# PSUM bank assignment and the matching semaphore waits for the expert hidden and output matmuls of both feed-forward layers

A Trainium2 kernel in raw Bass, reviewed for correctness before it was run.

## The reference

~~~python
import numpy as np
import jax
import jax.numpy as jnp
def _softmax(x, axis=-1):
    return jax.nn.softmax(x, axis=axis)
def _gelu(x):
    return jax.nn.gelu(x, approximate=True)
def _silu(x):
    return jax.nn.silu(x)
def _sigmoid(x):
    return jax.nn.sigmoid(x)
def _layernorm(x, axis=-1, eps=1e-05):
    m = jnp.mean(x, axis=axis, keepdims=True)
    v = jnp.var(x, axis=axis, keepdims=True)
    return (x - m) / jnp.sqrt(v + eps)
def _scatter_add(tgt, idx, src, axis=0):
    return tgt.at[idx].add(src)
def _segment_sum(src, seg, n):
    return jax.ops.segment_sum(src, seg, n)
kernel_name = 'mk_xattn_ffn_d2_seqx_r8_e43553'
def setup_inputs(seed: int=0):
    np.random.seed(seed)
    _w = jnp.asarray
    def _rec_inputs():
        import jax
        import jax.numpy as jnp
        _rk = jax.random.key(seed)
        x = 7.22e-05 + 1 * jax.random.normal(jax.random.fold_in(_rk, 1), (2, 256, 128), jnp.float32)
        _lenS = 256 - jax.random.randint(jax.random.fold_in(_rk, 7), (2,), 0, max(1, 256 // 4) + 1, jnp.int32)
        _lenS2 = 512 - jax.random.randint(jax.random.fold_in(_rk, 8), (2,), 0, max(1, 512 // 4) + 1, jnp.int32)
        _ctx_1024P = jax.random.normal(jax.random.fold_in(_rk, 11), (2, 16, 128), jnp.float32)
        _ctx_1024c = jax.random.dirichlet(jax.random.fold_in(_rk, 511), 0.3 * jnp.ones((16,), jnp.float32), (2, 512))
        _ctx_1024t = jnp.einsum('bsk,bkd->bsd', _ctx_1024c, _ctx_1024P)
        _ctx_1024t = _ctx_1024t * jax.lax.rsqrt(jnp.mean(jnp.square(_ctx_1024t)) + 1e-12) * 0.953939
        ctx_1024 = 4.13588e-05 + 0.999923 * (_ctx_1024t + 0.3 * jax.random.normal(jax.random.fold_in(_rk, 611), (2, 512, 128), jnp.float32))
        return (x, ctx_1024)
    x, ctx_1024 = _rec_inputs()
    def _L0_xattn_setup():
        import jax, jax.numpy as jnp
        import numpy as np
        D_MODEL = 128
        NUM_HEADS = 16
        D_K = D_MODEL // NUM_HEADS
        def _split_heads(x):
            B, S, _ = x.shape
            return x.reshape(B, S, NUM_HEADS, D_K).transpose(0, 2, 1, 3)
        key = jax.random.key(seed)
        ks = jax.random.split(key, 11)
        B, S = (4, 256)
        scale = 1.0 / np.sqrt(D_MODEL)
        inp = {'query': jax.random.normal(ks[0], (B, S, D_MODEL), jnp.float32), 'key': jax.random.normal(ks[1], (B, S, D_MODEL), jnp.float32), 'value': jax.random.normal(ks[2], (B, S, D_MODEL), jnp.float32), 'Wq': jax.random.normal(ks[3], (D_MODEL, D_MODEL), jnp.float32) * scale, 'bq': jnp.zeros((D_MODEL,), jnp.float32), 'Wk': jax.random.normal(ks[4], (D_MODEL, D_MODEL), jnp.float32) * scale, 'bk': jnp.zeros((D_MODEL,), jnp.float32), 'Wv': jax.random.normal(ks[5], (D_MODEL, D_MODEL), jnp.float32) * scale, 'bv': jnp.zeros((D_MODEL,), jnp.float32), 'Wo': jax.random.normal(ks[6], (D_MODEL, D_MODEL), jnp.float32) * scale, 'bo': jnp.zeros((D_MODEL,), jnp.float32)}
        return inp
    _L0_xattn_all = _L0_xattn_setup()
    _L0_xattn_in = {k: v for k, v in _L0_xattn_all.items() if k in ('Wq', 'bq', 'Wk', 'bk', 'Wv', 'bv', 'Wo', 'bo')}
    del _L0_xattn_all
    def _L0_ffn_setup():
        import jax, jax.numpy as jnp
        import numpy as np
        E, D, F, GATE_DIM = (8, 128, 512, 16)
        B, T = (2, 256)
        key = jax.random.key(seed)
        ks = jax.random.split(key, 7)
        s = 0.02
        return {'hidden_states': jax.random.normal(ks[0], (B, T, D), dtype=jnp.float32), 'w_red': jax.random.normal(ks[1], (D, GATE_DIM), dtype=jnp.float32) * s, 'wg': jax.random.normal(ks[2], (E, GATE_DIM), dtype=jnp.float32), 'w1': jax.random.normal(ks[3], (E, D, F), dtype=jnp.float32) * s, 'b1': jax.random.normal(ks[4], (E, F), dtype=jnp.float32) * s, 'w2': jax.random.normal(ks[5], (E, F, D), dtype=jnp.float32) * s, 'b2': jax.random.normal(ks[6], (E, D), dtype=jnp.float32) * s}
    _L0_ffn_all = _L0_ffn_setup()
    _L0_ffn_in = {k: v for k, v in _L0_ffn_all.items() if k in ('w_red', 'wg', 'w1', 'b1', 'w2', 'b2')}
    del _L0_ffn_all
    def _L1_xattn_setup():
        import jax, jax.numpy as jnp
        import numpy as np
        EMBED_DIM = 128
        Q_HEADS = 16
        KV_HEADS = 8
        HEAD_DIM = EMBED_DIM // Q_HEADS
        KV_EMBED = HEAD_DIM * KV_HEADS
        GROUPS = Q_HEADS // KV_HEADS
        LN_EPS = 1e-05
        RMS_EPS = 1e-06
        def _rms_norm(x):
            return x * jax.lax.rsqrt(jnp.mean(jnp.square(x), axis=-1, keepdims=True) + RMS_EPS)
        def _act_quant(x):
            scale = 127.0 / jnp.maximum(jnp.max(jnp.abs(x), axis=-1, keepdims=True), 1e-05)
            return jnp.clip(jnp.round(x * scale), -128.0, 127.0) / scale
        def _weight_quant(w):
            scale = 1.0 / jnp.maximum(jnp.mean(jnp.abs(w)), 1e-05)
            return jnp.clip(jnp.round(w * scale), -1.0, 1.0) / scale
        def _ste(a, q):
            return a + jax.lax.stop_gradient(q - a)
        def bit_linear(x, w):
            xn = _rms_norm(x)
            xq = _ste(xn, _act_quant(xn))
            wq = _ste(w, _weight_quant(w))
            return jnp.einsum('bni,oi->bno', xq, wq)
        key = jax.random.key(seed)
        ks = jax.random.split(key, 6)
        B, N, S, D = (16, 128, 32, EMBED_DIM)
        s = D ** (-0.5)
        return {'x': jax.random.normal(ks[0], (B, N, D), jnp.float32), 'y': jax.random.normal(ks[1], (B, S, D), jnp.float32), 'wq': jax.random.normal(ks[2], (D, D), jnp.float32) * s, 'wk': jax.random.normal(ks[3], (KV_EMBED, D), jnp.float32) * s, 'wv': jax.random.normal(ks[4], (KV_EMBED, D), jnp.float32) * s, 'wo': jax.random.normal(ks[5], (D, D), jnp.float32) * s, 'ln_gamma': jnp.ones((D,), jnp.float32), 'ln_beta': jnp.zeros((D,), jnp.float32)}
    _L1_xattn_all = _L1_xattn_setup()
    _L1_xattn_in = {k: v for k, v in _L1_xattn_all.items() if k in ('wq', 'wk', 'wv', 'wo', 'ln_gamma', 'ln_beta')}
    del _L1_xattn_all
    def _L1_ffn_setup():
        import jax, jax.numpy as jnp
        import numpy as np
        B, L, D = (2, 256, 128)
        E = 15
        H = D * 1
        K = 3
        T = 1.0
        key = jax.random.key(seed)
        ks = jax.random.split(key, 12)
        s = 0.02
        return {'x': jax.random.normal(ks[0], (B, L, D), dtype=jnp.float32), 'router_W': jax.random.normal(ks[1], (D, E), dtype=jnp.float32) * s, 'router_b': jnp.zeros((E,), dtype=jnp.float32), 'sW1': jax.random.normal(ks[2], (D, H), dtype=jnp.float32) * s, 'sb1': jnp.zeros((H,), dtype=jnp.float32), 'sW2': jax.random.normal(ks[3], (H, D), dtype=jnp.float32) * s, 'sb2': jnp.zeros((D,), dtype=jnp.float32), 'eW1': jax.random.normal(ks[4], (E, D, H), dtype=jnp.float32) * s, 'eb1': jnp.zeros((E, H), dtype=jnp.float32), 'eW2': jax.random.normal(ks[5], (E, H, D), dtype=jnp.float32) * s, 'eb2': jnp.zeros((E, D), dtype=jnp.float32)}
    _L1_ffn_all = _L1_ffn_setup()
    _L1_ffn_in = {k: v for k, v in _L1_ffn_all.items() if k in ('router_W', 'router_b', 'sW1', 'sb1', 'sW2', 'sb2', 'eW1', 'eb1', 'eW2', 'eb2')}
    del _L1_ffn_all
    return {'x': x, 'ctx_1024': ctx_1024, 'L0_xattn_Wq': _L0_xattn_in['Wq'], 'L0_xattn_bq': _L0_xattn_in['bq'], 'L0_xattn_Wk': _L0_xattn_in['Wk'], 'L0_xattn_bk': _L0_xattn_in['bk'], 'L0_xattn_Wv': _L0_xattn_in['Wv'], 'L0_xattn_bv': _L0_xattn_in['bv'], 'L0_xattn_Wo': _L0_xattn_in['Wo'], 'L0_xattn_bo': _L0_xattn_in['bo'], 'L0_ffn_w_red': _L0_ffn_in['w_red'], 'L0_ffn_wg': _L0_ffn_in['wg'], 'L0_ffn_w1': _L0_ffn_in['w1'], 'L0_ffn_b1': _L0_ffn_in['b1'], 'L0_ffn_w2': _L0_ffn_in['w2'], 'L0_ffn_b2': _L0_ffn_in['b2'], 'L1_xattn_wq': _L1_xattn_in['wq'], 'L1_xattn_wk': _L1_xattn_in['wk'], 'L1_xattn_wv': _L1_xattn_in['wv'], 'L1_xattn_wo': _L1_xattn_in['wo'], 'L1_xattn_ln_gamma': _L1_xattn_in['ln_gamma'], 'L1_xattn_ln_beta': _L1_xattn_in['ln_beta'], 'L1_ffn_router_W': _L1_ffn_in['router_W'], 'L1_ffn_router_b': _L1_ffn_in['router_b'], 'L1_ffn_sW1': _L1_ffn_in['sW1'], 'L1_ffn_sb1': _L1_ffn_in['sb1'], 'L1_ffn_sW2': _L1_ffn_in['sW2'], 'L1_ffn_sb2': _L1_ffn_in['sb2'], 'L1_ffn_eW1': _L1_ffn_in['eW1'], 'L1_ffn_eb1': _L1_ffn_in['eb1'], 'L1_ffn_eW2': _L1_ffn_in['eW2'], 'L1_ffn_eb2': _L1_ffn_in['eb2']}
def reference(x, ctx_1024, L0_xattn_Wq, L0_xattn_bq, L0_xattn_Wk, L0_xattn_bk, L0_xattn_Wv, L0_xattn_bv, L0_xattn_Wo, L0_xattn_bo, L0_ffn_w_red, L0_ffn_wg, L0_ffn_w1, L0_ffn_b1, L0_ffn_w2, L0_ffn_b2, L1_xattn_wq, L1_xattn_wk, L1_xattn_wv, L1_xattn_wo, L1_xattn_ln_gamma, L1_xattn_ln_beta, L1_ffn_router_W, L1_ffn_router_b, L1_ffn_sW1, L1_ffn_sb1, L1_ffn_sW2, L1_ffn_sb2, L1_ffn_eW1, L1_ffn_eb1, L1_ffn_eW2, L1_ffn_eb2):
    import jax
    import jax.numpy as jnp
    def _L0_xattn_ref(query, key, value, Wq, bq, Wk, bk, Wv, bv, Wo, bo):
        import jax, jax.numpy as jnp
        import numpy as np
        D_MODEL = 128
        NUM_HEADS = 16
        D_K = D_MODEL // NUM_HEADS
        def _split_heads(x):
            B, S, _ = x.shape
            return x.reshape(B, S, NUM_HEADS, D_K).transpose(0, 2, 1, 3)
        q = _split_heads(query @ Wq.T + bq)
        k = _split_heads(key @ Wk.T + bk)
        v = _split_heads(value @ Wv.T + bv)
        scores = jnp.einsum('bhqd,bhkd->bhqk', q, k) / jnp.sqrt(jnp.float32(D_K))
        attn = jax.nn.softmax(scores, axis=-1)
        out = jnp.einsum('bhqk,bhkd->bhqd', attn, v)
        B, H, Sq, dk = out.shape
        out = out.transpose(0, 2, 1, 3).reshape(B, Sq, D_MODEL)
        return out @ Wo.T + bo
    def _L0_ffn_ref(hidden_states, w_red, wg, w1, b1, w2, b2):
        import jax, jax.numpy as jnp
        import numpy as np
        E, D, F, GATE_DIM = (8, 128, 512, 16)
        B, T = (2, 256)
        b, t, c = hidden_states.shape
        x = hidden_states.reshape(-1, c)
        red = x @ w_red
        wg_n = wg / jnp.maximum(jnp.linalg.norm(wg, axis=1, keepdims=True), 0.0001)
        logits = red @ wg_n.T
        gates = jax.nn.softmax(logits, axis=1)
        idx = jnp.argmax(gates, axis=1)
        scores = jnp.take_along_axis(gates, idx[:, None], axis=1)
        h = jax.nn.gelu(jnp.einsum('td,edf->etf', x, w1) + b1[:, None, :], approximate=False)
        y = jnp.einsum('etf,efd->etd', h, w2) + b2[:, None, :]
        out = jnp.take_along_axis(y, idx[None, :, None], axis=0)[0]
        out = out * scores
        return out.reshape(b, t, c)
    def _L1_xattn_ref(x, y, wq, wk, wv, wo, ln_gamma, ln_beta):
        import jax, jax.numpy as jnp
        import numpy as np
        EMBED_DIM = 128
        Q_HEADS = 16
        KV_HEADS = 8
        HEAD_DIM = EMBED_DIM // Q_HEADS
        KV_EMBED = HEAD_DIM * KV_HEADS
        GROUPS = Q_HEADS // KV_HEADS
        LN_EPS = 1e-05
        RMS_EPS = 1e-06
        def _rms_norm(x):
            return x * jax.lax.rsqrt(jnp.mean(jnp.square(x), axis=-1, keepdims=True) + RMS_EPS)
        def _act_quant(x):
            scale = 127.0 / jnp.maximum(jnp.max(jnp.abs(x), axis=-1, keepdims=True), 1e-05)
            return jnp.clip(jnp.round(x * scale), -128.0, 127.0) / scale
        def _weight_quant(w):
            scale = 1.0 / jnp.maximum(jnp.mean(jnp.abs(w)), 1e-05)
            return jnp.clip(jnp.round(w * scale), -1.0, 1.0) / scale
        def _ste(a, q):
            return a + jax.lax.stop_gradient(q - a)
        def bit_linear(x, w):
            xn = _rms_norm(x)
            xq = _ste(xn, _act_quant(xn))
            wq = _ste(w, _weight_quant(w))
            return jnp.einsum('bni,oi->bno', xq, wq)
        B, N, D = x.shape
        S = y.shape[1]
        q = bit_linear(x, wq).reshape(B, N, Q_HEADS, HEAD_DIM)
        k = bit_linear(y, wk).reshape(B, S, KV_HEADS, HEAD_DIM)
        v = bit_linear(y, wv).reshape(B, S, KV_HEADS, HEAD_DIM)
        q = jnp.transpose(q, (0, 2, 1, 3)) / HEAD_DIM ** 0.5
        q = q.reshape(B, KV_HEADS, GROUPS, N, HEAD_DIM)
        k = jnp.transpose(k, (0, 2, 1, 3))
        v = jnp.transpose(v, (0, 2, 1, 3))
        scores = jnp.einsum('bhgnd,bhsd->bhgns', q, k)
        attn = jax.nn.softmax(scores, axis=-1)
        out = jnp.einsum('bhgns,bhsd->bhgnd', attn, v)
        out = jnp.transpose(out, (0, 3, 1, 2, 4)).reshape(B, N, D)
        mu = jnp.mean(out, axis=-1, keepdims=True)
        var = jnp.mean(jnp.square(out - mu), axis=-1, keepdims=True)
        out = (out - mu) * jax.lax.rsqrt(var + LN_EPS) * ln_gamma + ln_beta
        return bit_linear(out, wo)
    def _L1_ffn_ref(x, router_W, router_b, sW1, sb1, sW2, sb2, eW1, eb1, eW2, eb2):
        import jax, jax.numpy as jnp
        import numpy as np
        B, L, D = (2, 256, 128)
        E = 15
        H = D * 1
        K = 3
        T = 1.0
        b, l, d = x.shape
        n = b * l
        xt = x.reshape(n, d)
        shared = jax.nn.relu(xt @ sW1 + sb1) @ sW2 + sb2
        logits = xt @ router_W + router_b
        probs = jax.nn.softmax(logits / T, axis=-1)
        top_p, top_i = jax.lax.top_k(probs, K)
        cw = jnp.zeros((n, E), dtype=probs.dtype)
        cw = cw.at[jnp.arange(n)[:, None], top_i].set(top_p)
        h = jax.nn.relu(jnp.einsum('nd,edh->neh', xt, eW1) + eb1)
        ye = jnp.einsum('neh,ehd->ned', h, eW2) + eb2
        routed = jnp.einsum('ned,ne->nd', ye, cw)
        return (shared + routed).reshape(b, l, d)
    x = x + _L0_xattn_ref(_layernorm(x, axis=-1), ctx_1024, ctx_1024, L0_xattn_Wq, L0_xattn_bq, L0_xattn_Wk, L0_xattn_bk, L0_xattn_Wv, L0_xattn_bv, L0_xattn_Wo, L0_xattn_bo)
    x = x + _L0_ffn_ref(_layernorm(x, axis=-1), L0_ffn_w_red, L0_ffn_wg, L0_ffn_w1, L0_ffn_b1, L0_ffn_w2, L0_ffn_b2)
    x = x + _L1_xattn_ref(_layernorm(x, axis=-1), ctx_1024, L1_xattn_wq, L1_xattn_wk, L1_xattn_wv, L1_xattn_wo, L1_xattn_ln_gamma, L1_xattn_ln_beta)
    x = x + _L1_ffn_ref(_layernorm(x, axis=-1), L1_ffn_router_W, L1_ffn_router_b, L1_ffn_sW1, L1_ffn_sb1, L1_ffn_sW2, L1_ffn_sb2, L1_ffn_eW1, L1_ffn_eb1, L1_ffn_eW2, L1_ffn_eb2)
    return x
_drawn_inputs = setup_inputs
def setup_inputs(seed=0):
    import zlib
    import numpy as np
    out = dict(_drawn_inputs(seed))
    spreads = {'L0_xattn_bq': (0.0, 0.391),
     'L0_xattn_bk': (0.0, 2.0),
     'L0_xattn_bv': (0.0, 0.1),
     'L0_xattn_bo': (0.0, 0.1),
     'L1_xattn_ln_gamma': (1.0, 0.2),
     'L1_xattn_ln_beta': (0.0, 0.1),
     'L1_ffn_router_b': (0.0, 0.8),
     'L1_ffn_sb1': (0.0, 0.76),
     'L1_ffn_sb2': (0.0, 0.1),
     'L1_ffn_eb1': (0.0, 0.8),
     'L1_ffn_eb2': (0.0, 0.654)}
    factors = {'L0_ffn_w_red': 7.814,
     'L0_ffn_wg': 7.742,
     'L0_ffn_w1': 7.882,
     'L0_ffn_b1': 8.0,
     'L0_ffn_w2': 7.842,
     'L0_ffn_b2': 8.0,
     'L1_ffn_router_W': 4.9,
     'L1_ffn_eW1': 8.0,
     'L1_ffn_eW2': 8.0,
     'L1_ffn_sW1': 5.062}
    for name, (base, spread) in spreads.items():
        noise = np.random.default_rng([zlib.crc32(name.encode()), seed]).standard_normal(out[name].shape)
        drawn = base * np.exp(spread * noise) if base else spread * noise
        out[name] = jnp.asarray(drawn.astype(out[name].dtype))
    for name, factor in factors.items():
        out[name] = (out[name] * factor).astype(out[name].dtype)
    return out
~~~

## The kernel before

This version failed with a data race:

~~~text
PsumBankConflict: PSUM bank conflict (core 0): PE WRITE(MB) and the earlier DVE READ(MB) both use PSUM bank 5, partitions 0-31, and nothing orders them: the earlier instruction is DVE instruction #179 and engine PE is only synchronized with DVE instructions through #178. Two engines may not access one 2048-byte PSUM bank within the same 32-partition quadrant at the same time, reads included and whether or not their bytes overlap (here partitions 0-127 on DVE and 0-127 on PE): the bank is one single-ported RAM per partition and the hardware does not arbitrate. On trn2 the NEFF runs to completion and NRT reports TRAINIUM_NC_ERROR_TYPE_PSUM_COLLISION (NRT_EXEC_COMPLETED_WITH_ERR, code 1004), a colliding read can return corrupted data and a colliding Activation or DVE write is mostly dropped; measured for every pairing of a PE write, an Activation read or write and a DVE read or write in one block, clean across quadrants and across banks. Order the two with a semaphore wait, or put them on different banks. (neuron-cc's scheduler fences such pairs, in a pass concourse does not run; Tile serializes the accesses to each PSUM bank.)
[cut]
~~~

Parts that the change does not touch are left out, as marked.

~~~python
from contextlib import ExitStack
import numpy as np
import concourse.bass as bass
from concourse import mybir
F32 = mybir.dt.float32
BF16 = mybir.dt.bfloat16
U32 = mybir.dt.uint32
ALU = mybir.AluOpType
ACT = mybir.ActivationFunctionType
AX = mybir.AxisListType.X
P = 128
D = 128
B = 2
R = 2
NQ = R * P
NK = 512
KT = NK // P
H = 16
DH = D // H
NG = H // 4
E0, F0, GD = 8, 512, 16
FC = F0 // P
E1 = 15
TOP = 3
QSCALE = float(1.0 / np.sqrt(DH))
LN_EPS = 1e-5
MAGIC = 1.5 * 2.0 ** 23
TWO_ONES = float(np.array([0x3F803F80], np.uint32).view(np.float32)[0])
LOWEST = -3.0e38
MARK = 3.0e38
K_PART = (0, 1, 2, 0, 1, 0)
Q_PART = (0, 0, 0, 1, 1, 2)
K_RUNS = ((0, 3, 0, True), (3, 2, 0, True), (5, 1, 0, True))
Q_RUNS = ((0, 3, 0, False), (3, 2, 1, False), (5, 1, 2, False))
SHIFT_ROW = 8 * len(K_PART)
def value_head(layer, s):
    a, p = divmod(s, 8)
    return 2 * p + a if layer == 0 else 2 * (p // 2) + a
def key_group(layer, s):
    return s % 8 if layer == 0 else (s % 8) // 2
def build_schedule():
    steps = []
    def attention(layer, first, last, extra):
        g0, g1 = 8 * layer, 8 * layer + 8
        for g in range(first, last):
# ... lines 46 to 86 left out
    })
    def experts0(b, extra):
        for e in range(-1, E0):
            for q in range(2):
# ... lines 91 to 133 left out
    })
    def experts1(b, extra):
        for e in range(-2, E1 + 1):
            if e + 2 <= E1:
# ... lines 138 to 156 left out
SCHEDULE = build_schedule()
X_FILLS = {
# ... lines 159 to 165 left out
X_COUNT = {}
# ... lines 167 to 171 left out
ORDER = {}
for _s in SCHEDULE:
    ORDER.setdefault(_s[0], []).append(_s)
def nth(*step):
    return ORDER[step[0]].index(step) + 1
def transformer(nc, x, ctx, Wq, bq, Wk, bk, Wv, bv, Wo, bo, w_red, wg, w1, b1, w2, b2, wq1, wk1, wv1, wo1,
                gamma, beta, rW, rb, sW1, sb1, sW2, sb2, eW1, eb1, eW2, eb2, out):
    with ExitStack() as stack:
        def sb(name, shape, dt=F32):
            return stack.enter_context(nc.sbuf_tensor(name, shape, dt))
        def sem(name):
            return stack.enter_context(nc.semaphore(name))
# ... lines 184 to 236 left out
        K = [sb("K0", [P, B, 8, NK], BF16), sb("K1", [P, B, 4, NK], BF16)]
        Q = [sb(f"Q{n}", [P, B, H, NQ], BF16) for n in range(2)]
        V = [sb("V0", [P, B, KT, H, 32]), sb("V1", [P, B, KT, 8, 32])]
# ... lines 240 to 243 left out
        rsum = sb("rsum", [P, R, H])
        hid = prob[:, :, 0, :, :]
        hid1 = prob[:, 0, 0, :, :]
        w1s = sb("w1s", [P, E0, F0])
        w2s = sb("w2s", [P, E0, FC, D])
        b1r = sb("b1r", [E0 * FC, P])
        b1T = sb("b1T", [P, E0 * FC])
# ... lines 251 to 260 left out
        top0 = sb("top0", [P, R, 8])
        oh0 = sb("oh0", [P, B, R, E0])
        ntop0 = sb("ntop0", [P, B, R])
        lgk0 = sb("lgk0", [P, B, R, E0])
# ... lines 265 to 268 left out
        place = K[0][:, :, :, :].rearrange("p b g k -> p (b g k)").bitcast(F32)
        e1w, e2w = (place[:, n * (E1 + 1) * D:(n + 1) * (E1 + 1) * D].rearrange("p (e d) -> p e d", d=D) for n in range(2))
        e1r = sb("e1r", [E1 + 1, D])
        e1T = sb("e1T", [P, E1 + 1])
        e2r = sb("e2r", [E1 + 1, D])
        rWs = sb("rWs", [P, E1])
# ... lines 275 to 277 left out
        top1 = sb("top1", [P, R, 8])
        sel1 = sb("sel1", [P, R, E1])
        ntop1 = sb("ntop1", [P, R])
        ge1 = sb("ge1", [P, R, E1])
        gsum1 = sb("gsum1", [P, R])
        rsum1 = sb("rsum1", [P, R])
        cw = sb("cw", [P, B, R, E1 + 1])
        cwT = sb("cwT", [E1 + 1, NQ])
        k_dram = [[nc.dram_tensor(f"k_dram{n}{b}", [6, 2, 64 // (n + 1), NK], BF16, kind="Internal").ap() for b in range(B)]
                  for n in range(2)]
        q_dram = [[nc.dram_tensor(f"q_dram{n}{b}", [6, 2, 64, NQ], BF16, kind="Internal").ap() for b in range(B)]
                  for n in range(2)]
        SA = [stack.enter_context(nc.psum_tensor(f"SA{n}", [P, 512], F32)) for n in range(2)]
        SB = [stack.enter_context(nc.psum_tensor(f"SB{n}", [P, 512], F32)) for n in range(2)]
        OB = stack.enter_context(nc.psum_tensor("OB", [P, 512], F32))
        MB = stack.enter_context(nc.psum_tensor("MB", [P, 512], F32))
        X = [stack.enter_context(nc.psum_tensor(f"X{n}", [P, 512], F32)) for n in range(2)]
        YB = [OB, MB]
        HB = [SB[0], SB[1], SA[0], SA[1]]
        in_x, in_ctx, in_w0, in_bias0 = [sem("in_x0"), sem("in_x1")], [sem("in_ctx0"), sem("in_ctx1")], sem("in_w0"), sem("in_bias0")
        in_bo, in_gb, in_w1n = sem("in_bo"), sem("in_gb"), sem("in_w1n")
        in_route, in_f0, in_f1 = sem("in_route"), sem("in_f0"), sem("in_f1")
        s_ident, s_const, s_pfill, s_vfill = sem("s_ident"), sem("s_const"), sem("s_pfill"), sem("s_vfill")
        x_full = [sem("x0_full"), sem("x1_full")]
        x_read = [sem("x0_read"), sem("x1_read")]
        s_sa_full, s_sa_max = sem("s_sa_full"), sem("s_sa_max")
        s_mb_full, s_mb_read, s_shift = sem("s_mb_full"), sem("s_mb_read"), sem("s_shift")
        s_sb_full, s_exp = sem("s_sb_full"), sem("s_exp")
        s_ob_full, s_ob_read = sem("s_ob_full"), sem("s_ob_read")
        s_kp, s_qp = sem("s_kp"), sem("s_qp")
        s_kwr = [[sem(f"s_kwr{n}{b}") for b in range(B)] for n in range(2)]
        s_qwr = [[sem(f"s_qwr{n}{b}") for b in range(B)] for n in range(2)]
        s_kst = [[sem(f"s_kst{n}{b}") for b in range(B)] for n in range(2)]
        s_qst = [[sem(f"s_qst{n}{b}") for b in range(B)] for n in range(2)]
        s_stats, s_rstd, s_norm, s_sq, s_rms, s_quant = (sem("s_stats"), sem("s_rstd"), sem("s_norm"), sem("s_sq"),
                                                         sem("s_rms"), sem("s_quant"))
        s_xres, s_bqs = sem("s_xres"), sem("s_bqs")
        s_csq, s_cstat, s_cq = sem("s_csq"), sem("s_cstat"), sem("s_cq")
        s_wabs, s_walpha, s_wtern = sem("s_wabs"), sem("s_walpha"), sem("s_wtern")
        s_wgsq, s_wgnorm, s_wgn = sem("s_wgsq"), sem("s_wgnorm"), sem("s_wgn")
        s_pick, s_gate, s_cw = sem("s_pick"), sem("s_gate"), sem("s_cw")
        s_h0_full, s_h0, s_y0_full, s_y0 = sem("s_h0_full"), sem("s_h0"), sem("s_y0_full"), sem("s_y0")
        s_h1_full, s_h1, s_y1_full, s_y1 = sem("s_h1_full"), sem("s_h1"), sem("s_y1_full"), sem("s_y1")
        s_end0 = sem("s_end0")
        s_stored = sem("s_stored")
        s_v, s_p = sem("s_v"), sem("s_p")
        GQ = 8 * 2
        stage_in = {"q0": xin, "f0": x1, "q1": x2, "o1": att, "f1": x3}
        def fill_view(t):
            return t.rearrange("p g k -> p (g k)").bitcast(F32)
        def xread(bank, *step):
            return x_read[bank], X_COUNT[bank, step]
        def y_place(n, r):
            return YB[r][:, (n % 4) * D:(n % 4 + 1) * D]
        def split_group(g):
            return g // 8, g % 8 // NG, g % NG
        block = stack.enter_context(nc.Block())
        @block.sync
        def _(sp):
            sp.dma_start(xin[:, 0, :, :], x[0].rearrange("(r p) d -> p r d", p=P)).then_inc(in_x[0], 16)
            for b in range(B):
                sp.dma_start(cx[:, b * KT:(b + 1) * KT, :], ctx[b].rearrange("(k p) d -> p k d", p=P)).then_inc(in_ctx[b], 16)
                if b == 0:
                    sp.dma_start(xin[:, 1, :, :], x[1].rearrange("(r p) d -> p r d", p=P)).then_inc(in_x[1], 16)
            def stack_rows(parts, runs, dram, dst, written, done):
                rows, _, cols = parts.shape
                for j, m, part, rising in runs:
                    src = parts[:, part:part + m, :] if rising else parts[:, part:part + 1, :].broadcast_to([rows, m, cols])
                    sp.dma_start(dram[j:j + m].rearrange("m a r c -> (a r) m c"), src).then_inc(written, 16)
                sp.wait_ge(written, 16 * len(runs))
                for a in range(2):
                    sp.dma_start(dst(a)[64 * a:64 * a + SHIFT_ROW].rearrange("r s c -> r (s c)"),
                                 dram[:, a].rearrange("j (d s) c -> j d (s c)", d=DH)).then_inc(done, 16)
            for step in SCHEDULE:
# ... lines 352 to 374 left out
                elif step == ("hidden0", 0, 0, 0):
                    sp.wait_ge(s_sb_full, 8 * 8)
                    sp.dma_start(e1w[:, 0:E1, :], eW1.rearrange("e d h -> d e h")).then_inc(in_f1, 16)
                    sp.dma_start(e1w[:, E1, :], sW1).then_inc(in_f1, 16)
                    sp.dma_start(e2w[:, 0:E1, :], eW2.rearrange("e h d -> h e d")).then_inc(in_f1, 16)
                    sp.dma_start(e2w[:, E1, :], sW2).then_inc(in_f1, 16)
                elif kind == "store":
                    b = step[1]
                    sp.wait_ge(s_y1, (b + 1) * (E1 + 1) * R)
                    sp.dma_start(out[b].rearrange("(r p) d -> p r d", p=P), acc[:, b, :, :]).then_inc(s_stored, 16)
            sp.wait_ge(s_stored, 16 * B)
        @block.gpsimd
        def _(pool):
            count = [0]
            def then(ins):
                count[0] += 1
                ins.then_inc(s_p, 1)
# ... lines 392 to 397 left out
            pool.wait_ge(s_vfill, 2)
            pool.dma_start(bias3[:, 0:1], bq.rearrange("(p a d) -> a d p", p=8, a=2), allow_slow_non_contiguous=True).then_inc(in_bias0, 16)
            pool.dma_start(bias3[:, 1:2], bk.rearrange("(p a d) -> a d p", p=8, a=2), allow_slow_non_contiguous=True).then_inc(in_bias0, 16)
            pool.dma_start(bias3[:, 2:3], bv.rearrange("(p o) -> p o", o=1)).then_inc(in_bias0, 16)
            pool.dma_start(bo_b[:, :], bo.rearrange("(o d) -> o d", o=1).broadcast_to([P, D])).then_inc(in_bo, 16)
            for step in SCHEDULE:
                kind = step[0]
                if kind == "stats":
# ... lines 406 to 408 left out
                    pool.tensor_tensor(rstd[:, :], vareps[:, :], expo[:, 0:R], ALU.pow).then_inc(s_rstd, 1)
                elif kind == "norm" and step[1] in ("q1", "o1"):
                    pool.wait_ge(s_sq, NORMQ.index(step) + 1)
                    then(pool.tensor_scalar(ms[:, :], sumsq[:, :], 1.0 / D, 1e-6, ALU.mult, ALU.add))
                    pool.tensor_tensor(rms[:, :], ms[:, :], expo[:, 0:R], ALU.pow).then_inc(s_rms, 1)
                elif kind == "kproj" and step == ("kproj", 0, 0):
                    pool.memset(V[0][:, 0].rearrange("p k h c -> p (k h c)"), 1.0).then_inc(s_pfill, 1)
                    pool.memset(fill_view(K[0][:, 1]), TWO_ONES).then_inc(s_pfill, 1)
# ... lines 417 to 458 left out
        def _(act):
            for n, w in enumerate((Wk, Wq, Wv, Wo)):
                act.dma_start(w0n[:, n, :], w).then_inc(in_w0, 16)
            for step in SCHEDULE:
# ... lines 463 to 496 left out
                elif kind == "kproj":
# ... lines 498 to 504 left out
                    if n == 0:
                        act.activation(kf[:, :], X[0][:, :], ACT.Identity, bias=bias3[:, 1:2]).then_inc(x_read[0], 1)
                    else:
                        act.activation(kf[0:rows, :], X[0][0:rows, :], ACT.Copy).then_inc(x_read[0], 1)
                elif kind == "qproj":
# ... lines 510 to 513 left out
                    if n == 0:
                        act.wait_ge(s_bqs, 1)
                        act.activation(qf[:, :], X[1][:, 0:NQ], ACT.Identity, bias=bqs[:, :], scale=QSCALE).then_inc(x_read[1], 1)
                    else:
                        act.activation(qf[:, :], X[1][:, 0:NQ], ACT.Copy, scale=QSCALE).then_inc(x_read[1], 1)
# ... lines 519 to 526 left out
                elif kind == "max_rows":
                    g = step[1]
                    act.wait_ge(s_mb_full, g + 1)
                    if g >= 2:
                        act.wait_ge(s_shift, 16 * (g - 1))
                    act.activation(nm[:, g % 2, :], MB[0:4, 0:NQ], ACT.Copy).then_inc(s_mb_read, 1)
                elif kind == "exp":
                    _, g, i = step
                    if i == 0 and g >= 2:
                        act.wait_ge(s_ob_full, g - 1)
                    if i == 0 and g in (8, 9):
                        act.wait_ge(s_y0_full, B * E0 * R)
                    for u in range(2):
                        n = 8 * g + 2 * i + u
                        act.wait_ge(s_sb_full, n + 1)
                        act.activation(prob[:, g % 2, i, 2 * u:2 * u + 2, :].rearrange("p k q -> p (k q)"), SB[u][:, :],
                                       ACT.Exp).then_inc(s_exp, 1)
                elif kind == "values" and step[2] == KT - 1:
                    g = step[1]
                    act.wait_ge(s_ob_full, g + 1)
                    if g % NG == 0 and g:
                        n, b, _ = split_group(g - 1)
                        act.wait_ge(x_full[1], X_COUNT[1, ("out_turn", n, b)])
                    act.activation(oT[:, g % NG, :], OB[:, 0:NQ], ACT.Copy).then_inc(s_ob_read, 1)
                elif kind == "gate_exp0":
                    b = step[1]
                    act.wait_ge(s_gate, LOGITS0[b])
                    for r in range(R):
                        act.activation(ge0[:, b, r, :], lgk0[:, b, r, :], ACT.Exp, bias=ntop0[:, b, r:r + 1],
                                       accum_out=gsum0[:, b, r:r + 1]).then_inc(s_pick, 1)
                elif kind == "logits1":
                    b = step[1]
                    act.wait_ge(s_gate, LOGITS1[b])
                    for r in range(R):
                        act.activation(ge1[:, r, :], lg1[:, r, 0:E1], ACT.Exp, bias=ntop1[:, r:r + 1],
                                       accum_out=gsum1[:, r:r + 1]).then_inc(s_pick, 1)
                elif kind == "hidden0":
                    _, b, e, q = step
                    if b == 0 and e < 2 and q == 0:
                        act.wait_ge(s_ob_full, 8)
                    if (b, e, q) == (0, 0, 0):
                        act.wait_ge(*xread(0, "bias_turn"))
                    n = b * E0 + e
                    if n >= 2:
                        act.wait_ge(s_y0_full, R * (n - 1))
                    act.wait_ge(s_h0_full, 2 * n + q + 1)
                    for c in range(2 * q, 2 * q + 2):
                        last = act.activation(hid[:, n % 2, c, :], SB[q][:, (c % 2) * NQ:(c % 2 + 1) * NQ], ACT.Gelu,
                                              bias=b1T[:, e * FC + c:e * FC + c + 1])
                    last.then_inc(s_h0, 1)
                elif kind == "hidden1":
                    _, b, e = step
                    n = b * (E1 + 1) + e
                    if n == 0:
                        act.wait_ge(s_ob_full, GQ)
                    if n >= 4:
                        act.wait_ge(s_y1_full, R * (n - 3))
                    act.wait_ge(s_h1_full, n + 1)
                    act.activation(hid1[:, n % 4, :], HB[n % 4][:, 0:NQ], ACT.Relu, bias=e1T[:, e:e + 1]).then_inc(s_h1, 1)
        @block.vector
        def _(dve):
            count = [0]
            def then(ins):
                count[0] += 1
                ins.then_inc(s_v, 1)
                dve.wait_ge(s_v, count[0])
            def split(full, rest, parts, done):
                then(dve.tensor_copy(parts[:, 0, :], full))
                then(dve.tensor_tensor(rest, full, parts[:, 0, :], ALU.subtract))
                then(dve.tensor_copy(parts[:, 1, :], rest))
                dve.tensor_tensor(parts[:, 2, :], rest, parts[:, 1, :], ALU.subtract).then_inc(done, 1)
            dve.memset(fill_view(K[0][:, 0]), TWO_ONES).then_inc(s_const, 1)
            dve.memset(ones[:, :], 1.0).then_inc(s_const, 1)
            then(dve.memset(halves[:, :], 0.0))
            for a in range(2):
                last = dve.memset(halves[64 * a:64 * a + 64, 64 * a:64 * a + 64], 1.0)
            last.then_inc(s_const, 1)
# ... lines 604 to 608 left out
            last.then_inc(s_const, 1)
            dve.memset(cw[:, :, :, E1:E1 + 1], 1.0).then_inc(s_const, 1)
            for step in SCHEDULE:
                kind = step[0]
# ... lines 613 to 637 left out
                elif kind == "norm":
# ... lines 639 to 659 left out
                    last.then_inc(s_sq, 1)
                    then(dve.tensor_reduce(amax[:, :], hn[:, b, :, :], AX, ALU.max, apply_absolute_value=True))
                elif kind == "quant":
                    _, stage, b = step
# ... lines 664 to 675 left out
                elif kind == "turn":
                    _, stage, b = step
                    dve.wait_ge(x_full[0], X_COUNT[0, step])
                    dve.tensor_copy(hT[:, b, :], X[0][:, 0:NQ]).then_inc(x_read[0], 1)
                elif kind == "kproj":
                    _, n, b = step
# ... lines 682 to 694 left out
                elif kind == "scores":
                    _, g, i = step
                    for r in range(R):
# ... lines 698 to 700 left out
                        dve.wait_ge(s_sa_full, n + 1)
                        dve.tensor_reduce(mx[:, g % 2, r, i:i + 1], SA[r][:, :], AX, ALU.max).then_inc(s_sa_max, 1)
                elif kind == "bias_turn":
                    dve.wait_ge(x_full[0], X_COUNT[0, step])
                    dve.tensor_copy(b1T[:, :], X[0][:, 0:E0 * FC])
                    dve.tensor_copy(e1T[:, :], X[0][:, 64:64 + E1 + 1]).then_inc(x_read[0], 1)
                    dve.wait_ge(in_route, 16 * 9)
                    dve.tensor_tensor_reduce(wgsq[:, :], wgn[:, :], wgn[:, :], 1.0, 0.0, ALU.mult, ALU.add,
                                             wgs[:, 0:1]).then_inc(s_wgsq, 1)
                elif kind == "ctx_measure":
                    dve.wait_ge(s_csq, 1)
                    dve.tensor_reduce(cstat[:, 0, :], csq[:, :, :], AX, ALU.add)
                    dve.tensor_reduce(cstat[:, 1, :], cx[:, :, :], AX, ALU.max, apply_absolute_value=True).then_inc(s_csq, 1)
                elif kind == "ctx_quant":
                    dve.wait_ge(s_csq, 2)
# ... lines 716 to 725 left out
                elif kind == "w1_measure":
                    dve.wait_ge(in_w1n, 64)
                    dve.tensor_reduce(wsum[:, :], w1n[:, :, :], AX, ALU.add, apply_absolute_value=True).then_inc(s_wabs, 1)
                    dve.wait_ge(x_full[1], X_COUNT[1, step])
                    for n, size in enumerate((D * D, D * D // 2, D * D)):
# ... lines 731 to 783 left out
                elif kind == "logits0":
# ... lines 785 to 796 left out
                    for r in range(R):
                        last = dve.match_replace(mr0[:, r, :], rep0[:, r, :], lg0[:, r, :], MARK)
                    then(last)
                    dve.tensor_tensor(oh0[:, b, :, :], mr0[:, :, 0:E0], lg0[:, :, 0:E0], ALU.not_equal).then_inc(s_cw, 1)
                elif kind == "pick0":
                    b = step[1]
                    dve.wait_ge(x_full[0], X_COUNT[0, step])
                    dve.tensor_copy(ohT[:, :], X[0][0:E0, 0:NQ]).then_inc(x_read[0], 1)
                    dve.wait_ge(x_full[1], X_COUNT[1, step])
                    dve.tensor_copy(acc[:, b].rearrange("p r d -> p (r d)"), X[1][:, 0:NQ]).then_inc(x_read[1], 1)
                elif kind == "output0":
                    _, b, e, r = step
                    n = R * (b * E0 + e) + r
                    dve.wait_ge(s_y0_full, n + 1)
                    if e == 0:
                        dve.wait_ge(*xread(1, "pick0", b))
                    else:
                        dve.wait_ge(s_y0, n - 1)
                    dve.scalar_tensor_tensor(acc[:, b, r, :], y_place(n // R, r), oh0[:, b, r, e:e + 1], acc[:, b, r, :],
                                             ALU.mult, ALU.add).then_inc(s_y0, 1)
                elif kind == "end0":
                    b = step[1]
                    dve.wait_ge(s_pick, GATE_EXP0[b] + R)
                    dve.wait_ge(s_y0, (b + 1) * E0 * R)
                    then(dve.reciprocal(score0[:, b, :], gsum0[:, b, :]))
                    for r in range(R):
                        last = dve.scalar_tensor_tensor(x2[:, b, r, :], acc[:, b, r, :], score0[:, b, r:r + 1],
                                                        x1[:, b, r, :], ALU.mult, ALU.add)
                    last.then_inc(s_end0, 1)
                elif kind == "logits1":
                    b = step[1]
                    dve.wait_ge(x_full[1], X_COUNT[1, step])
                    dve.tensor_tensor(lg1[:, :, 0:E1], X[1][:, 0:R * E1].rearrange("p (r e) -> p r e", r=R),
                                      rb_b[:, :].unsqueeze(1).broadcast_to([P, R, E1]), ALU.add).then_inc(x_read[1], 1)
                    dve.wait_ge(*xread(1, *step))
                    for r in range(R):
                        last = dve.max(top1[:, r, :], lg1[:, r, :])
# ... lines 834 to 838 left out
                    then(last)
                    then(dve.tensor_tensor(sel1[:, :, :], mr1[:, :, 0:E1], lg1[:, :, 0:E1], ALU.not_equal))
                elif kind == "pick1":
                    b = step[1]
                    dve.wait_ge(s_pick, EXP1[b])
                    then(dve.reciprocal(rsum1[:, :], gsum1[:, :]))
                    for r in range(R):
                        last = dve.scalar_tensor_tensor(cw[:, b, r, 0:E1], ge1[:, r, :], rsum1[:, r:r + 1], sel1[:, r, :],
                                                        ALU.mult, ALU.mult)
                    last.then_inc(s_cw, 1)
                    dve.wait_ge(x_full[0], X_COUNT[0, step])
                    dve.tensor_copy(cwT[:, :], X[0][0:E1 + 1, 0:NQ]).then_inc(x_read[0], 1)
                    dve.wait_ge(x_full[1], X_COUNT[1, step])
                    dve.tensor_tensor(acc[:, b].rearrange("p r d -> p (r d)"), X[1][:, 0:NQ],
                                      x3[:, b].rearrange("p r d -> p (r d)"), ALU.add).then_inc(x_read[1], 1)
                elif kind == "output1":
                    _, b, e, r = step
                    n = R * (b * (E1 + 1) + e) + r
                    dve.wait_ge(s_y1_full, n + 1)
                    if e == 0:
                        dve.wait_ge(*xread(1, "pick1", b))
                    else:
                        dve.wait_ge(s_y1, n - 1)
                    dve.scalar_tensor_tensor(acc[:, b, r, :], y_place(n // R, r), cw[:, b, r, e:e + 1], acc[:, b, r, :],
                                             ALU.mult, ALU.add).then_inc(s_y1, 1)
        @block.tensor
        def _(pe):
            pe.wait_ge(s_ident, 2)
            pe.wait_ge(s_const, 3)
            def fill(bank, step):
                n = X_COUNT[bank, step]
                if n > 1:
                    pe.wait_ge(x_read[bank], n - 1)
            for step in SCHEDULE:
                kind = step[0]
                if kind == "ctx_turn" or kind == "ctxq_turn":
                    c = step[1]
                    src = cx if kind == "ctx_turn" else csq
                    fill(c, step)
                    if kind == "ctx_turn":
                        pe.wait_ge(in_ctx[c], 16)
                    else:
# ... lines 881 to 890 left out
                elif kind == "w1_measure":
                    fill(1, step)
                    pe.wait_ge(s_wabs, 1)
                    for n in range(3):
                        last = pe.matmul(X[1][:, n:n + 1], (halves if n == 1 else ones)[:, :], wsum[:, n:n + 1],
                                         start=True, stop=True)
                    last.then_inc(x_full[1], 1)
                elif kind == "w1_turn":
# ... lines 899 to 919 left out
                elif kind == "kproj":
# ... lines 921 to 925 left out
                    pe.matmul(X[0][0:rows, :], wT[n][:, 0, 0:rows], ctxT[:, b * NK:(b + 1) * NK],
                              start=True, stop=True).then_inc(x_full[0], 1)
                elif kind == "vproj":
                    _, n, b = step
# ... lines 930 to 932 left out
                    for k in range(KT):
                        last = pe.matmul(X[1][:, k * w:(k + 1) * w], ctxT[:, b * NK + k * P:b * NK + (k + 1) * P],
                                         wT[n][:, 2, 0:w], start=True, stop=True)
                    last.then_inc(x_full[1], 1)
                elif kind == "qproj":
                    _, n, b = step
                    fill(1, step)
                    pe.wait_ge(*xread(0, "turn", ("q0", "q1")[n], b))
                    pe.matmul(X[1][:, 0:NQ], wT[n][:, 1, :], hT[:, b, :], start=True, stop=True).then_inc(x_full[1], 1)
                elif kind == "scores":
                    _, gg, i = step
# ... lines 944 to 948 left out
                    for r in range(R):
                        u = 8 * gg + 2 * i + r
                        if u >= 2:
                            pe.wait_ge(s_sa_max, u - 1)
                        pe.matmul(SA[r][:, :], Q[n][:, b, s, r * P:(r + 1) * P], K[n][:, b, key_group(n, s), :],
                                  start=True, stop=True).then_inc(s_sa_full, 1)
                elif kind == "max_rows":
                    g = step[1]
                    pe.wait_ge(s_sa_max, 8 * (g + 1))
                    if g:
                        pe.wait_ge(s_mb_read, g)
                    if g == 8:
                        pe.wait_ge(s_y0, B * E0 * R)
                    for r in range(R):
                        last = pe.matmul(MB[0:4, r * P:(r + 1) * P], mx[:, g % 2, r, :], negident[:, :], start=True, stop=True)
# ... lines 964 to 982 left out
                elif kind == "values":
                    _, gg, kt = step
                    n, b, g = split_group(gg)
                    if kt == 0:
# ... lines 987 to 990 left out
                        if gg == 8:
                            pe.wait_ge(s_y0, B * E0 * R)
                    for j in range(4):
                        last = pe.matmul(OB[32 * j:32 * j + 32, 0:NQ], V[n][:, b, kt, value_head(n, 4 * g + j), :],
                                         prob[:, gg % 2, j, kt, :], start=(kt == 0), stop=(kt == KT - 1))
                    if kt == KT - 1:
# ... lines 997 to 1015 left out
                elif kind == "out_proj":
# ... lines 1017 to 1019 left out
                    for r in range(R):
                        last = pe.matmul(X[1][:, r * D:(r + 1) * D], attT[:, b, r * P:(r + 1) * P], wT[n][:, 3, :],
                                         start=True, stop=True)
                    last.then_inc(x_full[1], 1)
                elif kind == "red0":
                    b = step[1]
                    fill(0, step)
                    pe.wait_ge(*xread(0, "turn", "f0", b))
                    pe.matmul(X[0][0:GD, 0:NQ], wreds[:, :], hT[:, b, :], start=True, stop=True).then_inc(x_full[0], 1)
                elif kind == "logits0":
                    b = step[1]
                    fill(1, step)
                    pe.wait_ge(*xread(0, "red0", b))
                    for r in range(R):
                        last = pe.matmul(X[1][:, r * E0:(r + 1) * E0], redT[:, r * P:(r + 1) * P], wgT[:, :], start=True, stop=True)
                    last.then_inc(x_full[1], 1)
                elif kind == "pick0":
# ... lines 1037 to 1039 left out
                    for r in range(R):
                        last = pe.transpose(X[0][0:E0, r * P:(r + 1) * P], oh0[:, b, r, :], ident[:, :])
                    last.then_inc(x_full[0], 1)
                    fill(1, step)
                    pe.wait_ge(*xread(0, *step))
                    for r in range(R):
                        last = pe.matmul(X[1][:, r * D:(r + 1) * D], ohT[:, r * P:(r + 1) * P], b2r[:, :], start=True, stop=True)
                    last.then_inc(x_full[1], 1)
                elif kind == "hidden0":
                    _, b, e, q = step
                    n = b * E0 + e
                    if n == 0 and q == 0:
                        pe.wait_ge(s_exp, 64)
                        pe.wait_ge(in_f0, 64)
                    if n >= 1:
                        pe.wait_ge(s_h0, 2 * n + q - 1)
                    for c in range(2 * q, 2 * q + 2):
                        last = pe.matmul(SB[q][:, (c % 2) * NQ:(c % 2 + 1) * NQ], w1s[:, e, c * P:(c + 1) * P], hT[:, b, :],
                                         start=True, stop=True)
                    last.then_inc(s_h0_full, 1)
                elif kind == "output0":
                    _, b, e, r = step
                    n = b * E0 + e
                    pe.wait_ge(s_h0, 2 * n + 2)
                    if n == 0 and r == 0:
                        pe.wait_ge(s_ob_read, 8)
                        pe.wait_ge(s_mb_read, 8)
                    if n >= 4:
                        pe.wait_ge(s_y0, R * (n - 4) + r + 1)
                    for c in range(FC):
                        last = pe.matmul(y_place(n, r), hid[:, n % 2, c, r * P:(r + 1) * P], w2s[:, e, c, :],
                                         start=(c == 0), stop=(c == FC - 1))
                    last.then_inc(s_y0_full, 1)
                elif kind == "logits1":
                    b = step[1]
                    fill(1, step)
                    pe.wait_ge(*xread(0, "turn", "f1", b))
                    for r in range(R):
                        last = pe.matmul(X[1][:, r * E1:(r + 1) * E1], hT[:, b, r * P:(r + 1) * P], rWs[:, :], start=True, stop=True)
                    last.then_inc(x_full[1], 1)
                elif kind == "pick1":
                    b = step[1]
                    fill(0, step)
                    pe.wait_ge(s_cw, CW_AT["pick1", b])
                    for r in range(R):
                        last = pe.transpose(X[0][0:E1 + 1, r * P:(r + 1) * P], cw[:, b, r, :], ident[:, :])
                    last.then_inc(x_full[0], 1)
                    fill(1, step)
                    pe.wait_ge(*xread(0, *step))
                    for r in range(R):
                        last = pe.matmul(X[1][:, r * D:(r + 1) * D], cwT[:, r * P:(r + 1) * P], e2r[:, :], start=True, stop=True)
                    last.then_inc(x_full[1], 1)
                elif kind == "hidden1":
                    _, b, e = step
                    n = b * (E1 + 1) + e
                    if n == 0:
                        pe.wait_ge(s_exp, 128)
                        pe.wait_ge(in_f1, 64)
                    if n == 2:
                        pe.wait_ge(s_sa_max, 8 * GQ)
                    if n >= 4:
                        pe.wait_ge(s_h1, n - 3)
                    pe.matmul(HB[n % 4][:, 0:NQ], e1w[:, e, :], hT[:, b, :], start=True, stop=True).then_inc(s_h1_full, 1)
                elif kind == "output1":
                    _, b, e, r = step
                    n = b * (E1 + 1) + e
                    pe.wait_ge(s_h1, n + 1)
                    if n == 0 and r == 0:
                        pe.wait_ge(s_ob_read, GQ)
                        pe.wait_ge(s_mb_read, GQ)
                    if n >= 4:
                        pe.wait_ge(s_y1, R * (n - 4) + r + 1)
                    pe.matmul(y_place(n, r), hid1[:, n % 4, r * P:(r + 1) * P], e2w[:, e, :],
                              start=True, stop=True).then_inc(s_y1_full, 1)
def _counts():
    gate, pick, cws = 0, 0, 0
    logits0, logits1, gexp0, exp1, cw_at = {}, {}, {}, {}, {}
    norm, normq = [], []
    for s in SCHEDULE:
        if s[0] == "norm":
            (norm if s[1] in ("q0", "f0", "f1") else normq).append(s)
        if s[0] in ("logits0", "logits1"):
            gate += 1
            (logits0 if s[0] == "logits0" else logits1)[s[1]] = gate
        if s[0] == "gate_exp0":
            gexp0[s[1]] = pick
            pick += R
        if s[0] == "logits1":
            pick += R
            exp1[s[1]] = pick
        if s[0] in ("logits0", "pick1"):
            cws += 1
            cw_at[s[0], s[1]] = cws
    return logits0, logits1, gexp0, exp1, cw_at, norm, normq
LOGITS0, LOGITS1, GATE_EXP0, EXP1, CW_AT, NORM, NORMQ = _counts()
_INS = ["x", "ctx_1024", "L0_xattn_Wq", "L0_xattn_bq", "L0_xattn_Wk", "L0_xattn_bk", "L0_xattn_Wv", "L0_xattn_bv",
# ... lines 1136 to 1139 left out
def kernel(**inputs):
# ... lines 1141 to 1144 left out
    for name in _INS:
        a = np.ascontiguousarray(inputs[name])
        arrays[f"in_{name}_dram"] = a
        args.append(nc.dram_tensor(f"in_{name}_dram", a.shape, mybir.dt.from_np(a.dtype), kind="ExternalInput").ap())
    args.append(nc.dram_tensor("out_0_dram", (B, NQ, D), F32, kind="ExternalOutput").ap())
    transformer(nc, *args)
    r = _run(nc, [arrays], core_ids=[0])
    return r.results[0]["out_0_dram"]
~~~

## The change

The change stops an expert output matmul on PE from writing a PSUM bank while DVE still reads an earlier result from that bank. In the first layer each row tile keeps one bank and one result slot, and PE waits until DVE has consumed the previous expert's result from it. In the second layer the hidden matmuls alternate between the two `SB` banks. Each expert's two row-tile outputs share one of four rotating banks, so up to four experts are in flight and ordering is kept per bank.

~~~diff
--- before.py
+++ after.py
@@ -292,9 +292,9 @@
         OB = stack.enter_context(nc.psum_tensor("OB", [P, 512], F32))
         MB = stack.enter_context(nc.psum_tensor("MB", [P, 512], F32))
         X = [stack.enter_context(nc.psum_tensor(f"X{n}", [P, 512], F32)) for n in range(2)]
         YB = [OB, MB]
-        HB = [SB[0], SB[1], SA[0], SA[1]]
+        Y1 = [OB, MB, SA[0], SA[1]]
         in_x, in_ctx, in_w0, in_bias0 = [sem("in_x0"), sem("in_x1")], [sem("in_ctx0"), sem("in_ctx1")], sem("in_w0"), sem("in_bias0")
         in_bo, in_gb, in_w1n = sem("in_bo"), sem("in_gb"), sem("in_w1n")
         in_route, in_f0, in_f1 = sem("in_route"), sem("in_f0"), sem("in_f1")
         s_ident, s_const, s_pfill, s_vfill = sem("s_ident"), sem("s_const"), sem("s_pfill"), sem("s_vfill")
@@ -326,10 +326,8 @@
         def fill_view(t):
             return t.rearrange("p g k -> p (g k)").bitcast(F32)
         def xread(bank, *step):
             return x_read[bank], X_COUNT[bank, step]
-        def y_place(n, r):
-            return YB[r][:, (n % 4) * D:(n % 4 + 1) * D]
         def split_group(g):
             return g // 8, g % 8 // NG, g % NG
         block = stack.enter_context(nc.Block())
         @block.sync
@@ -581,9 +579,9 @@
                         act.wait_ge(s_ob_full, GQ)
                     if n >= 4:
                         act.wait_ge(s_y1_full, R * (n - 3))
                     act.wait_ge(s_h1_full, n + 1)
-                    act.activation(hid1[:, n % 4, :], HB[n % 4][:, 0:NQ], ACT.Relu, bias=e1T[:, e:e + 1]).then_inc(s_h1, 1)
+                    act.activation(hid1[:, n % 4, :], SB[n % 2][:, 0:NQ], ACT.Relu, bias=e1T[:, e:e + 1]).then_inc(s_h1, 1)
         @block.vector
         def _(dve):
             count = [0]
             def then(ins):
@@ -811,9 +809,9 @@
                     if e == 0:
                         dve.wait_ge(*xread(1, "pick0", b))
                     else:
                         dve.wait_ge(s_y0, n - 1)
-                    dve.scalar_tensor_tensor(acc[:, b, r, :], y_place(n // R, r), oh0[:, b, r, e:e + 1], acc[:, b, r, :],
+                    dve.scalar_tensor_tensor(acc[:, b, r, :], YB[r][:, 0:D], oh0[:, b, r, e:e + 1], acc[:, b, r, :],
                                              ALU.mult, ALU.add).then_inc(s_y0, 1)
                 elif kind == "end0":
                     b = step[1]
                     dve.wait_ge(s_pick, GATE_EXP0[b] + R)
@@ -853,14 +851,14 @@
                                       x3[:, b].rearrange("p r d -> p (r d)"), ALU.add).then_inc(x_read[1], 1)
                 elif kind == "output1":
                     _, b, e, r = step
                     n = R * (b * (E1 + 1) + e) + r
-                    dve.wait_ge(s_y1_full, n + 1)
+                    dve.wait_ge(s_y1_full, n - r + R)
                     if e == 0:
                         dve.wait_ge(*xread(1, "pick1", b))
                     else:
                         dve.wait_ge(s_y1, n - 1)
-                    dve.scalar_tensor_tensor(acc[:, b, r, :], y_place(n // R, r), cw[:, b, r, e:e + 1], acc[:, b, r, :],
+                    dve.scalar_tensor_tensor(acc[:, b, r, :], Y1[n // R % 4][:, r * D:(r + 1) * D], cw[:, b, r, e:e + 1], acc[:, b, r, :],
                                              ALU.mult, ALU.add).then_inc(s_y1, 1)
         @block.tensor
         def _(pe):
             pe.wait_ge(s_ident, 2)
@@ -1063,12 +1061,12 @@
                     pe.wait_ge(s_h0, 2 * n + 2)
                     if n == 0 and r == 0:
                         pe.wait_ge(s_ob_read, 8)
                         pe.wait_ge(s_mb_read, 8)
-                    if n >= 4:
-                        pe.wait_ge(s_y0, R * (n - 4) + r + 1)
+                    if n >= 1:
+                        pe.wait_ge(s_y0, R * n + r - 1)
                     for c in range(FC):
-                        last = pe.matmul(y_place(n, r), hid[:, n % 2, c, r * P:(r + 1) * P], w2s[:, e, c, :],
+                        last = pe.matmul(YB[r][:, 0:D], hid[:, n % 2, c, r * P:(r + 1) * P], w2s[:, e, c, :],
                                          start=(c == 0), stop=(c == FC - 1))
                     last.then_inc(s_y0_full, 1)
                 elif kind == "logits1":
                     b = step[1]
@@ -1094,23 +1092,23 @@
                     n = b * (E1 + 1) + e
                     if n == 0:
                         pe.wait_ge(s_exp, 128)
                         pe.wait_ge(in_f1, 64)
-                    if n == 2:
-                        pe.wait_ge(s_sa_max, 8 * GQ)
-                    if n >= 4:
-                        pe.wait_ge(s_h1, n - 3)
-                    pe.matmul(HB[n % 4][:, 0:NQ], e1w[:, e, :], hT[:, b, :], start=True, stop=True).then_inc(s_h1_full, 1)
+                    if n >= 2:
+                        pe.wait_ge(s_h1, n - 1)
+                    pe.matmul(SB[n % 2][:, 0:NQ], e1w[:, e, :], hT[:, b, :], start=True, stop=True).then_inc(s_h1_full, 1)
                 elif kind == "output1":
                     _, b, e, r = step
                     n = b * (E1 + 1) + e
                     pe.wait_ge(s_h1, n + 1)
                     if n == 0 and r == 0:
                         pe.wait_ge(s_ob_read, GQ)
                         pe.wait_ge(s_mb_read, GQ)
-                    if n >= 4:
-                        pe.wait_ge(s_y1, R * (n - 4) + r + 1)
-                    pe.matmul(y_place(n, r), hid1[:, n % 4, r * P:(r + 1) * P], e2w[:, e, :],
+                    if n == 2 and r == 0:
+                        pe.wait_ge(s_sa_max, 8 * GQ)
+                    if n >= 4 and r == 0:
+                        pe.wait_ge(s_y1, R * (n - 3))
+                    pe.matmul(Y1[n % 4][:, r * D:(r + 1) * D], hid1[:, n % 4, r * P:(r + 1) * P], e2w[:, e, :],
                               start=True, stop=True).then_inc(s_y1_full, 1)
 def _counts():
     gate, pick, cws = 0, 0, 0
     logits0, logits1, gexp0, exp1, cw_at = {}, {}, {}, {}, {}
~~~

## The check

The check is the build for the chip, then a run in the instruction-level simulator with its race detector on. The run must end, and the outputs must be finite and agree with the reference within bounds. The ways it can end:

A. it passes
B. a data race: two accesses to the same memory (SBUF, PSUM or DRAM) that nothing orders, a PSUM bank conflict among them
C. a semaphore race: a wait that different increments can meet, or an increment or clear that is not ordered with a wait and can change what the wait sees
D. deadlock or hang: instructions wait on each other for ever, whether the build finds the cycle, the simulator stops, or the run times out
E. NaN or inf turns up in an output or on the way
F. wrong values: finite, but they differ from the reference by more than the check allows
G. a read of memory that was never written or still holds another tile's data, or an access out of bounds
H. the build refuses the kernel: no space, an operand or instruction that the hardware rules do not allow, or a check of the builder such as low-precision accumulation
I. the chip stops the program with an error

## The review, before the run

**`output0` banks (OB, MB).** PE writes `YB[r][:, 0:D]` and DVE reads it in `scalar_tensor_tensor`.
- The earlier user of that bank is expert n-1 at the same r, which is DVE index 2(n-1)+r. Its completion makes `s_y0` equal 2n+r-1.
- PE waits `pe.wait_ge(s_y0, R * n + r - 1)`. For n=1, r=1 that is 2, so DVE's first MB read has finished. For n=8, r=0 it is 15, which is batch 0, expert 7, r=0. Both are exact.
- At n=0 the waits `s_ob_read >= 8` and `s_mb_read >= 8` cover ACT's reads. The r=1 write follows them on the same PE queue.
- The four `c` matmuls form one accumulation group per bank, with no other group open in that bank.

**Handover to layer-1 attention.** `max_rows` at g=8 and `values` at gg=8 both wait for `s_y0 >= 32`, so OB and MB are drained. PE's last `output0` waits for `s_h0 >= 32`, so SB is free as well.

**`hidden1` banks (SB).** PE writes `SB[n % 2]` and ACT reads it.
- Reuse is by n-2, whose ACT read brings `s_h1` to n-1. The wait is `pe.wait_ge(s_h1, n - 1)` for n>=2.
- n=0 waits for `s_exp >= 128`, which is 16 groups of 8, and n=1 inherits that wait.
- Hidden work runs two experts ahead, so two banks suffice and the wait points backward in the schedule.

**`output1` banks (`Y1`).**
- OB and MB are gated by `GQ` = 16 reads each. The SA banks are gated at n=2 by `s_sa_max >= 128`, which matches 16·4·2 DVE reductions.
- From n=4, PE waits for `s_y1 >= 2(n-3)`, so both DVE reads of expert n-4 are done before r=0 is written. The r=1 write follows in PE order.
- The r=0 read must not overlap the r=1 write in the same bank. DVE waits for `s_y1_full >= n - r + R`. With DVE's n = 2m+r this is 2m+2, so both matmuls have finished.
- The second `start=True` clears written bits, not data (the Trainium skill, "PSUM — Partial Sum Buffer"). Neither half accumulates.

**SBUF reuse.**
- `hid1[:, n % 4]` is rewritten after `s_y1_full >= 2(n-3)`, so PE's reads of expert n-4 are done.
- `hid[:, n % 2]` is rewritten after `s_y0_full >= 2(n-1)`.
- The `acc` read-modify-write is ordered by `s_y0` or `s_y1 >= n - 1`.

**Indices and names.** `Y1[n // R % 4]` on DVE equals `Y1[n % 4]` on PE. Column slices match, and two 128-column fp32 results fit one bank. Every visible use of `HB` and `y_place` is replaced. Each of `s_y0`, `s_y1`, `s_h1` and `s_y1_full` has a single incrementing engine.

**Least trusted place.** DVE's r=0 step in `output1` now waits for PE's r=1 step, which is later in the schedule.
- This deadlocks if a step placed between the two makes PE wait on DVE's work in that same step. `pick1` is such a step, because PE waits for `s_cw` there.
- The body of `experts1` is not shown. Its visible loop is per expert, without the inner `q` loop of `experts0`, which suggests that the two row tiles are adjacent and the extra steps fall outside the pair.

**Other residual risk.** The previous run stopped at DVE #179, probably early in the first expert phase. Later code, including layer 1 and the output comparison, may not have been exercised in that run. Visible X accesses are guarded by `fill` and `x_read`, and SA by `s_sa_max >= u - 1`. Arithmetic is unchanged, but top-1 and top-3 choices are sensitive to near ties.

Chances: A 80%, B 6%, C 2%, D 5%, E 1%, F 4%, G 1%, H 1%, I 0%.

Forecast: A

## The result

The version passed the check.

## Why

The earlier run decides what had to be fixed. PE wrote MB while "the earlier DVE READ(MB)" was unordered, and PE was "only synchronized with DVE instructions through #178", one short of #179.

In the visible code of that version the only DVE reads of MB are the r=1 reads in `output0` and `output1`, because `max_rows` reads MB on ACT. The old `y_place` put four experts in one bank per r, in separate columns. In `output0` PE waited on DVE only with `if n >= 4: pe.wait_ge(s_y0, R * (n - 4) + r + 1)`, and `output1` used the same form with `s_y1`. That protects columns, but the rule concerns the bank.

**`output0`.** The wait is now `pe.wait_ge(s_y0, R * n + r - 1)` for n >= 1.
- Reads go in the order (expert 0, r=0), (expert 0, r=1), and so on. The read of expert n-1 at r is therefore number 2(n-1)+r+1 = 2n+r-1.
- At n=1, r=1 the wait is 2, which is the second read, expert 0's MB read.
- A value one lower, 1, would admit the write after the OB read alone. That would leave the MB read unordered, the same kind of conflict as before.

**`output1`, write after read.** Both halves of one expert share `Y1[n % 4]`, so expert n must wait for both reads of expert n-4.
- `if n >= 4 and r == 0: pe.wait_ge(s_y1, R * (n - 3))` gives 2 at n=4, which is both reads of expert 0. The r=1 write follows in PE order.
- The old form `R * (n - 4) + r + 1` would give 1 at r=0, with one read of that bank still open.

**`output1`, read after write.** DVE now waits `dve.wait_ge(s_y1_full, n - r + R)`.
- For expert m this is 2m+2 at either r, so both matmuls into the bank have finished.
- The old `n + 1` would be 2m+1 at r=0. DVE could then read the first half while PE wrote the second half of the same bank.

**`SB` and `SA`.** Hidden results now use two banks, with `if n >= 2: pe.wait_ge(s_h1, n - 1)`.
- At n=2 this is 1, which is ACT's read of expert 0. Keeping the four-bank wait would let PE overwrite a bank ACT had not yet read.
- The `SA` banks became output banks, so `pe.wait_ge(s_sa_max, 8 * GQ)` moved from the hidden step to the output step at n=2. It waits for 128 reductions, from 16 groups of 4 steps with 2 row tiles each.

**Progress.** In code order, PE's r=0 matmul comes first, then PE's r=1 matmul. DVE's r=0 read waits for the second of them. A step between the two PE matmuls that needed DVE's later work would close a cycle. The run ended, so no such cycle exists.

**Numbers.** Each `output1` half is one matmul with `start=True, stop=True`, so nothing accumulates across the second start. DVE and PE agree on columns: `r * D:(r + 1) * D` in layer 1 and `0:D` in layer 0.

**Not settled.** The message does not say which trip #179 belongs to, and its text is cut. Whether the old layer-1 code would also have been reported, and whether each layer-1 wait is necessary on its own, was not run.

## On a chip

The pass shows that the conflicting PSUM accesses are ordered in the simulator; the Trainium skill page "PSUM — Partial Sum Buffer" says the chip itself does not arbitrate such collisions, so the chip relies on these same semaphores. The page "ScalarE: Activation LUTs" says activation results come from piecewise cubics with a per-function error budget, and nothing shown says how closely the simulator follows them, so numerical agreement on a chip was not run.

## The review in hindsight

The review was right. The deciding step was treating the bank, not the column slice, as the thing to order. It then worked out three of the changed waits: 2n+r-1 in layer 0, 2(n-3) on PE in layer 1, and 2m+2 on DVE in layer 1. The last one answers the new layout, which puts both row tiles of an expert in one bank.

It also named the right price of that wait: DVE's r=0 step depends on PE's later r=1 step. It could not close this from the visible lines of `experts1`, and it gave D 5% accordingly. The finished run closed it.

One flaw is that "probably early in the first expert phase" was never counted out. The error gives an instruction number and a bank, and both layers read MB on DVE at r=1, so the message alone does not place it. If the number counts DVE's instructions in order, layer 1 can be ruled out: 128 `scores` reductions, 32 `output0` reads and more than 19 other visible DVE instructions come before the first `output1` read. The forecast did not depend on that guess.

## What to carry to other kernels

When results from several trips share a PSUM bank and 32-partition quadrant in different columns, compute each wait per bank and quadrant: the writer must wait for every earlier read of anything in them by another engine, and a reader must wait for every write into them by another engine that is not itself ordered after that read. When a change moves from one slot per bank to several, or the reverse, recompute every wait on both sides with real trip numbers, because a count that suited the old layout can be short by one. When a reader is made to wait for a later producer step, also check that no step between the two needs that reader.
